# A change to a kernel

A Trainium2 kernel in Tile for eight cores. Each change is traced through the code before it is run; then its result is given, and at the end why.

## The kernel

This version passes the check below.

~~~python
import numpy as np
from concourse import mybir
import concourse.bass as bass
from concourse.bass import RegisterHandles, RuntimeValue
BF = mybir.dt.bfloat16
F32 = mybir.dt.float32
HF = mybir.dt.float16
I32 = mybir.dt.int32
ALU = mybir.AluOpType
ACT = mybir.ActivationFunctionType
ET = mybir.EngineType
AX = mybir.AxisListType
GROUPS = [list(range(8))]
def input_shard_spec():
    eight = ("core_a", "core_b", "hbm")
    return {"L0_attn_x": ("core_a", None, None), "L0_ffn_w1": (eight, None), "L0_ffn_w2": (eight, None),
            "L0_ffn_w3": (eight, None)}
def _tables():
    hd, heads, n = 32, 8, 512
    t = np.linspace(0.0, 1.0, hd // 2).astype(np.float32)
    thetas = np.repeat((1.0 / np.float32(10000.0) ** t).astype(np.float32), 2)
    pos = (np.arange(n, dtype=np.float32)[:, None] * thetas[None, :]).astype(np.float64)
    sin, cos = np.sin(pos), np.cos(pos)
    sins = sin * np.where(np.arange(hd) % 2 == 0, -1.0, 1.0)
    gam = 1.0 - np.exp(np.linspace(np.log(1 / 32), np.log(1 / 64), heads))
    r = np.arange(128)
    gp = gam[:, None] ** r[None, :]
    gm = gam[:, None] ** (-r[None, :].astype(np.float64)) / np.sqrt(hd)
    qk = np.zeros((4, 128, 2, 2, 2, 128))
    kt = np.zeros((4, 128, 3, 2, 8, 32))
    cv = np.zeros((4, 128, 4))
    for i in range(4):
        for p in range(128):
            for g in range(2):
                h, d = g * 4 + p // 32, p % 32
                for cs, tab in enumerate((cos, sins)):
                    qk[i, p, cs, g, 0] = tab[128 * i + r, d] * gp[h]
                    qk[i, p, cs, g, 1] = tab[128 * i + r, d] * gm[h]
        for c in range(3):
            cv[i, :, c] = 0.0 if c < i else -1e30
            if c < i:
                dec = gam[None, :] ** (128 * i - (128 * c + r))[:, None] / np.sqrt(hd)
                for cs, tab in enumerate((cos, sins)):
                    kt[i, :, c, cs] = tab[128 * c:128 * c + 128][:, None, :] * dec[:, :, None]
        cv[i, :, 3] = 1e-5
    cb = np.zeros((128, 512))
    cb[:, 0:128] = np.eye(128)
    cb[:, 128:256] = (r[None, :] >= r[:, None])
    cb[:, 256:384] = (r[None, :] // 32 == r[:, None] // 32)
    cb[:, 384:512] = (r[None, :] == (r[:, None] ^ 1))
    cf = np.zeros((128, 12))
    for h in range(4):
        cf[:, h] = (r // 32 == h)
    for h in range(8):
        cf[:, 4 + h] = 0.25 * (r // 16 == h)
    return (qk.reshape(4 * 128, 1024).astype(np.float16), kt.reshape(4 * 128, 1536).astype(np.float16),
            cv.reshape(4 * 128, 4).astype(np.float32), cb.astype(np.float16), cf.astype(np.float32))
def kernel(tc, ins, outs):
    with tc.manual_schedule():
        _kernel(tc, ins, outs)
def _kernel(tc, ins, outs):
    nc = tc.nc
    out = outs[0]
    V, S, G, T = nc.vector, nc.scalar, nc.gpsimd, nc.tensor
    qk_np, kt_np, cv_np, cb_np, cf_np = _tables()
    qk_d = nc.inline_tensor(qk_np, name="qk_tab")
    kt_d = nc.inline_tensor(kt_np, name="kt_tab")
    cv_d = nc.inline_tensor(cv_np, name="cv_tab")
    cb_d = nc.inline_tensor(cb_np, name="cb_tab")
    cf_d = nc.inline_tensor(cf_np, name="cf_tab")
    with tc.sbuf_pool(name="sb", bufs=1) as P:
        psum = tc.psum_pool(name="ps", bufs=1)
        PS = psum.__enter__()
        def sb(name, shape, dt=HF):
            return P.tile(shape, dt, name=name, tag=name)
        def ps_tp(dt=HF):
            return PS.tile([128, 512 if dt == F32 else 1024], dt, name="tp", tag="tp", bufs=2)
        def ps_mm():
            return PS.tile([128, 2, 512], F32, name="mm", tag="mm", bufs=2)
        def ps_sm():
            return PS.tile([128, 512], F32, name="sm", tag="sm", bufs=2)
        SP = nc.sync
        def wload(eng, dst, name):
            eng.dma_start(out=dst, in_=ins[name].rearrange("(kc p) n -> p kc n", p=128))
        x = ins["L0_attn_x"]
        brow = sb("brow", [1, 8 * 256], BF)
        BQ, BK, BG, BO, LQ, LV, LO = range(7)
        xb = sb("xb", [128, 3, 256], BF)
        cb = sb("cb", [128, 512])
        wq = sb("wq", [128, 2, 256], BF)
        wk = sb("wk", [128, 2, 256], BF)
        wv = sb("wv", [128, 3, 256], BF)
        wg = sb("wg", [128, 2, 256], BF)
        xo = sb("xo", [128, 256], BF)
        qkt = sb("qkt", [128, 2, 512])
        ktab = sb("ktab", [128, 3, 2, 256])
        cv = sb("cv", [128, 4], F32)
        cf = sb("cf", [128, 12], F32)
        gnw = sb("gnw", [128, 256], BF)
        gnb = sb("gnb", [128, 256], BF)
        w12 = sb("w12", [88, 2, 256], BF)
        w3r = sb("w3r", [32, 704], BF)
        wo = sb("wo", [128, 2, 256], BF)
        l1w = {n: sb("l1" + n, [128, 16, 2, 16], BF) for n in ("Wq", "Wk", "Wv")}
        l1wo = sb("l1wo", [128, 2, 256], BF)
        wr = sb("wr", [9, 256], BF)
        weg = sb("weg", [128, 2, 8, 352], BF)
        wsg = sb("wsg", [128, 2, 1408], BF)
        wdn = sb("wdn", [128, 17, 256], BF)
        dum = sb("dum", [128, 1], F32)
        V.memset(dum[:], 0.0)
        zz = sb("zz", [128, 512], BF)
        V.memset(zz[:], 0.0)
        V.memset(wv[:, 2, :], 0.0)
        S.activation(dum[:], dum[:], ACT.Silu)
        SP.dma_start(out=xb[:], in_=x[0, 0:384, :].rearrange("(c p) f -> p c f", p=128))
        S.dma_start(out=cb[:], in_=cb_d[:, :])
        wload(SP, wk[:], "L0_attn_w_k")
        wload(S, wq[:], "L0_attn_w_q")
        wload(SP, wv[:, 0:2, :], "L0_attn_w_v")
        S.dma_start(out=wv[0:1, 2, :], in_=ins["L0_attn_b_v"][:].unsqueeze(0))
        SP.dma_start(out=brow[:, BK * 256:(BK + 1) * 256], in_=ins["L0_attn_b_k"][:].unsqueeze(0))
        SP.dma_start(out=brow[:, BQ * 256:(BQ + 1) * 256], in_=ins["L0_attn_b_q"][:].unsqueeze(0))
        S.dma_start(out=w12[:, 0, :], in_=ins["L0_ffn_w1"][:, :])
        SP.dma_start(out=w12[:, 1, :], in_=ins["L0_ffn_w2"][:, :])
        S.dma_start(out=w3r[:], in_=ins["L0_ffn_w3"][:, :])
        pid = G.partition_id()
        blk = pid % 4
        G.dma_start(out=xo[:], in_=x[0, bass.ds(blk * 128, 128), :])
        G.dma_start(out=cv[:], in_=cv_d[bass.ds(blk * 128, 128), :])
        G.dma_start(out=qkt[:].rearrange("p a b -> p (a b)"), in_=qk_d[bass.ds(blk * 128, 128), :])
        G.dma_start(out=ktab[:].rearrange("p a b c -> p (a b c)"), in_=kt_d[bass.ds(blk * 128, 128), :])
        wload(SP, wg[:], "L0_attn_w_g")
        SP.dma_start(out=brow[:, BG * 256:(BG + 1) * 256], in_=ins["L0_attn_b_g"][:].unsqueeze(0))
        SP.dma_start(out=cf[:], in_=cf_d[:, :])
        SP.dma_start(out=gnw[:], in_=ins["L0_attn_gn_weight"][:].unsqueeze(0).broadcast_to((128, 256)))
        SP.dma_start(out=gnb[:], in_=ins["L0_attn_gn_bias"][:].unsqueeze(0).broadcast_to((128, 256)))
        wload(SP, wo[:], "L0_attn_w_o")
        SP.dma_start(out=brow[:, BO * 256:(BO + 1) * 256], in_=ins["L0_attn_b_o"][:].unsqueeze(0))
        ident = cb[:, 0:128]
        tri = cb[:, 128:256]
        bmask = cb[:, 256:384]
        swp = cb[:, 384:512]
        ones = sb("ones", [1, 128], BF)
        V.memset(ones[:], 1.0)
        onesm = sb("onesm", [128, 128], F32)
        V.memset(onesm[:], 1.0)
        mhalf = sb("mhalf", [128, 1], F32)
        V.memset(mhalf[:], -0.5)
        eps = sb("eps", [128, 1], F32)
        V.memset(eps[:], 1e-5)
        ab = sb("ab", [128, 4], F32)
        V.memset(ab[:], 0.0)
        snd = sb("snd", [128, 544], BF)
        V.memset(snd[:], 0.0)
        va = sb("va", [128, 4, 16, 17])
        V.memset(va[:, :, :, 16:17], 1.0)
        vpid = V.partition_id()
        def warm(n):
            t = ps_tp(F32)
            for _ in range(n):
                T.matmul(t[:], zz[:, 0:128], zz[:], start=True, stop=True)
        def act_set(fn):
            S.activation(dum[:], eps[:], fn)
        def layernorm(psrc, dst, nm, on_act=True):
            st = sb("st" + nm, [128, 6], F32)
            mv = sb("mv" + nm, [128, 2], F32)
            rs = sb("rs" + nm, [128, 1], F32)
            V.bn_stats(st[:], psrc)
            V.bn_aggr(mv[:], st[:])
            if on_act:
                S.activation(rs[:], mv[:, 1:2], ACT.Sqrt, bias=eps[:])
                V.reciprocal(rs[:], rs[:])
                V.tensor_scalar(dst, psrc, mv[:, 0:1], rs[:], ALU.subtract, ALU.mult)
            else:
                V.tensor_scalar(rs[:], mv[:, 1:2], 1.0, 1e-5, ALU.mult, ALU.add)
                G.tensor_tensor(rs[:], rs[:], mhalf[:], ALU.pow)
                V.tensor_scalar(dst, psrc, mv[:, 0:1], rs[:], ALU.subtract, ALU.mult)
        def hview(ap, d=32):
            return ap.rearrange("p (h d) -> p h d", d=d)
        xT = sb("xT", [128, 2, 512], BF)
        xoT = xT[:, :, 384:512]
        warm(6)
        identb = sb("identb", [128, 128], BF)
        V.tensor_copy(identb[:], ident)
        identb = identb[:]
        nidentb = sb("nidentb", [128, 128], BF)
        V.tensor_scalar(nidentb[:], ident, -1.0, None, ALU.mult)
        nidentb = nidentb[:]
        tp = ps_tp(BF)
        for k in range(2):
            for c in range(3):
                T.transpose(tp[:, k * 512 + c * 128:k * 512 + (c + 1) * 128], xb[:, c, k * 128:(k + 1) * 128], identb)
        V.tensor_copy(xT[:, 0, 0:384], tp[:, 0:384])
        V.tensor_copy(xT[:, 1, 0:384], tp[:, 512:896])
        tp2 = ps_tp(BF)
        for k in range(2):
            T.transpose(tp2[:, k * 128:(k + 1) * 128], xo[:, k * 128:(k + 1) * 128], identb)
        V.tensor_copy(xoT, tp2[:, 0:256].rearrange("p (k r) -> p k r", k=2))
        def brw(i, n=1):
            return brow[:, i * 256:(i + 1) * 256].unsqueeze(1).broadcast_to((1, n, 256))
        kmm = ps_mm()
        kps = kmm[:].rearrange("p a b -> p (a b)")
        for c in range(3):
            for k in range(2):
                T.matmul(kps[:, c * 256:(c + 1) * 256], xT[:, k, c * 128:(c + 1) * 128], wk[:, k, :], start=(c != 1 and k == 0), stop=False, skip_group_check=True)
        qkps = ps_sm()
        for g in range(2):
            for t, (wt, bi) in enumerate(((wq, BQ), (wk, BK))):
                o = qkps[:, g * 256 + t * 128:g * 256 + (t + 1) * 128]
                for k in range(2):
                    T.matmul(o, wt[:, k, g * 128:(g + 1) * 128], xoT[:, k, :], start=(g == 0 and t == 0 and k == 0), stop=False, skip_group_check=True)
        for t, bi in ((1, BK), (0, BQ)):
            for g in range(2):
                o = qkps[:, g * 256 + t * 128:g * 256 + (t + 1) * 128]
                T.matmul(o, brow[:, bi * 256 + g * 128:bi * 256 + (g + 1) * 128], ones[:], start=False, stop=True, skip_group_check=True)
        T.matmul(kmm[:, 0, :], ones[:], brw(BK, 2), start=False, stop=True, skip_group_check=True)
        T.matmul(kmm[:, 1, 0:256], ones[:], brw(BK), start=False, stop=True, skip_group_check=True)
        qk16 = sb("qk16", [128, 512])
        S.copy(qk16[:], qkps[:])
        qks = ps_sm()
        T.matmul(qks[:], swp, qk16[:], start=True, stop=True)
        kraw = sb("kraw", [128, 768])
        S.copy(kraw[:], kps[:, 0:768])
        scr = sb("scr", [128, 704], BF)
        for j in range(2):
            S.activation(scr[0:88, 0:256], w12[:, j, :], ACT.Abs, accum_out=ab[0:88, j:j + 1])
        S.activation(scr[0:32, :], w3r[:], ACT.Abs, accum_out=ab[0:32, 2:3])
        wvm = sb("wvm", [128, 24], F32)
        wvc = sb("wvc", [128, 3, 256])
        V.tensor_reduce(wvm[:], wv[:].rearrange("p k (h d) -> p (k h) d", d=32), axis=AX.X, op=ALU.add)
        V.tensor_scalar(wvm[:], wvm[:], 1.0 / 32, None, ALU.mult)
        G.tensor_tensor(wvc[:].rearrange("p k (h d) -> p (k h) d", d=32), wv[:].rearrange("p k (h d) -> p (k h) d", d=32),
                        wvm[:].unsqueeze(2).broadcast_to((128, 24, 32)), ALU.subtract)
        gtile = ps_tp(F32)
        gps = gtile[:, 0:256]
        for k in range(2):
            T.matmul(gps, xoT[:, k, :], wg[:, k, :], start=(k == 0), stop=False)
        T.matmul(gps, ones[:], brw(BG), start=False, stop=True)
        warm(3)
        vmm = ps_mm()
        vps = vmm[:].rearrange("p a b -> p (a b)")
        for c in (3, 2, 0, 1):
            for k in range(2):
                T.matmul(vps[:, c * 256:(c + 1) * 256], xT[:, k, c * 128:(c + 1) * 128], wvc[:, k, :], start=(c in (3, 0) and k == 0), stop=False, skip_group_check=True)
        for b in (1, 0):
            T.matmul(vmm[:, b, :], ones[:], wvc[0:1, 2, :].unsqueeze(1).broadcast_to((1, 2, 256)), start=False, stop=True, skip_group_check=True)
        qkm = sb("qkm", [128, 2, 512])
        V.tensor_tensor(qkm[:, 0], qk16[:], qkt[:, 0], ALU.mult)
        V.tensor_tensor(qkm[:, 1], qks[:], qkt[:, 1], ALU.mult)
        qkT = sb("qkT", [128, 2, 2, 128])
        V.tensor_tensor(qkT[:].rearrange("p g t r -> p (g t r)"), qkm[:, 0], qkm[:, 1], ALU.add)
        qbd = sb("qbd", [128, 2, 4, 128])
        for h in range(4):
            if h < 2:
                V.tensor_scalar(qbd[:, :, h, :], qkT[:, :, 0, :], cf[:, h:h + 1], None, ALU.mult)
            else:
                S.activation(qbd[:, :, h, :], qkT[:, :, 0, :], ACT.Copy, scale=cf[:, h:h + 1])
        V.memset(l1w["Wq"][0:1, 0, 0, 0:1], 0.0)
        for nme in ("Wq", "Wk", "Wv"):
            SP.dma_start(out=l1w[nme][:], in_=ins["L1_attn_" + nme].rearrange("h (p kc) d -> p h kc d", kc=2))
        for j, nme in ((LQ, "L1_attn_bq"), (LV, "L1_attn_bv")):
            SP.dma_start(out=brow[:, j * 256:(j + 1) * 256], in_=ins[nme][:, :].rearrange("h d -> (h d)").unsqueeze(0))
        SP.dma_start(out=brow[:, LO * 256:(LO + 1) * 256], in_=ins["L1_attn_bo"][:].unsqueeze(0))
        wload(SP, l1wo[:], "L1_attn_Wo")
        SP.dma_start(out=wr[0:8, :], in_=ins["L1_ffn_W_router"][:, :])
        SP.dma_start(out=wr[8:9, :], in_=ins["L1_ffn_W_sgate"][:, :])
        SP.dma_start(out=wsg[:], in_=ins["L1_ffn_Ws_gate_up"].rearrange("(kc p) i -> p kc i", p=128))
        sg = sb("sg", [128, 256])
        S.activation(sg[:], gps, ACT.Silu)
        vw = sb("vw", [128, 4, 256])
        for b in (1, 0):
            S.copy(vw[:, 2 * b:2 * b + 2, :].rearrange("p c f -> p (c f)"), vmm[:, b, :])
        vo = vw[:, 3, :]
        ktc = sb("ktc", [128, 3, 256])
        kts = sb("kts", [128, 3, 256])
        kt = (ktc, kts)
        V.tensor_tensor(ktc[:], kraw[:].rearrange("p (c f) -> p c f", c=3), ktab[:, :, 0, :], ALU.mult)
        ksw = kraw[:].rearrange("p (c m two) -> p c m two", c=3, two=2)
        tsw = ktab[:, :, 1, :].rearrange("p c (m two) -> p c m two", two=2)
        dsw = kts[:].rearrange("p c (m two) -> p c m two", two=2)
        for a in range(2):
            G.tensor_tensor(dsw[:, :, :, a], ksw[:, :, :, 1 - a], tsw[:, :, :, a], ALU.mult)
        abe = sb("abe", [128, 8, 4], F32)
        with tc.collective(replica_groups=GROUPS, shared_outs=[abe[:]], sems=1) as cc:
            (recv,) = cc.sems
            inc = cc.remote_dma_broadcast_einops(abe[:], ab[:], remote_sem=recv, repeat="R p f -> S p R f")
            cc.wait_inc(recv, inc, acquire=[abe[:]])
        sgw = sb("sgw", [128, 256])
        sgb = sb("sgb", [128, 256])
        G.tensor_tensor(sgw[:], sg[:], gnw[:], ALU.mult)
        G.tensor_tensor(sgb[:], sg[:], gnb[:], ALU.mult)
        stp = ps_mm()
        for g in range(2):
            T.matmul(stp[:, g, :], qkT[:, g, 1, :], qbd[:, g].rearrange("p h r -> p (h r)"), start=True, stop=True)
        sps = ps_mm()
        for g in range(2):
            for c in range(3):
                for t in range(2):
                    T.matmul(sps[:, g, 0:128], kt[t][:, c, g * 128:(g + 1) * 128], vw[:, c, g * 128:(g + 1) * 128],
                             start=(c == 0 and t == 0), stop=(c == 2 and t == 1))
        gsum = ps_tp(F32)
        T.matmul(gsum[:, 0:32], onesm[:], abe[:].rearrange("p r c -> p (r c)"), start=True, stop=True)
        gs = sb("gs", [128, 4], F32)
        thr = sb("thr", [128, 2, 4], F32)
        pT = sb("pT", [128, 2, 4, 128])
        V.tensor_tensor(pT[:, 0], stp[:, 0, :].rearrange("p (h r) -> p h r", h=4), tri.unsqueeze(1).broadcast_to((128, 4, 128)), ALU.mult)
        praw = sb("praw", [128, 4, 128])
        S.copy(praw[:].rearrange("p h r -> p (h r)"), stp[:, 1, :])
        act_set(ACT.Sqrt)
        sbd = sb("sbd", [128, 2, 128])
        V.tensor_tensor(pT[:, 1], praw[:], tri.unsqueeze(1).broadcast_to((128, 4, 128)), ALU.mult)
        V.tensor_tensor(sbd[:], sps[:, :, 0:128], bmask.unsqueeze(1).broadcast_to((128, 2, 128)), ALU.mult)
        V.tensor_reduce(gs[:], gsum[:, 0:32].rearrange("p (r c) -> p c r", c=4), axis=AX.X, op=ALU.add)
        V.tensor_scalar(thr[:, 0, :], gs[:], 0.5 / 180224, 0.5e-8, ALU.mult, ALU.add)
        V.tensor_scalar(thr[:, 1, :], gs[:], -0.5 / 180224, -0.5e-8, ALU.mult, ALU.add)
        q12 = sb("q12", [88, 2, 2, 256], BF)
        q3 = sb("q3", [32, 2, 704], BF)
        for s_, op in enumerate((ALU.is_gt, ALU.is_lt)):
            for j in range(2):
                V.tensor_scalar(q12[:, s_, j, :], w12[:, j, :], thr[0:88, s_, j:j + 1], None, op)
        ret = ps_mm()
        for g in range(2):
            T.matmul(ret[:, g, 0:128], qkT[:, g, 0, :], sbd[:, g, :], start=True, stop=False, skip_group_check=True)
            for h in range(4):
                T.matmul(ret[:, g, h * 32:(h + 1) * 32], pT[:, g, h, :], vo[:, g * 128 + h * 32:g * 128 + (h + 1) * 32],
                         start=False, stop=(h == 3), skip_group_check=True)
        qtp = ps_tp(F32)
        for j in range(2):
            for k in range(2):
                for s_, idm in enumerate((identb, nidentb)):
                    T.matmul(qtp[:, (j * 2 + k) * 88:(j * 2 + k + 1) * 88], q12[:, s_, j, k * 128:(k + 1) * 128], idm[0:88, 0:88], start=(s_ == 0), stop=(s_ == 1))
        sq = sb("sq", [128, 2, 128], F32)
        ss = sb("ss", [128, 8], F32)
        u0 = sb("u0", [128, 256])
        rv = sb("rv", [128, 256], F32)
        V.tensor_copy(rv[:].rearrange("p (g c) -> p g c", g=2), ret[:, :, 0:128])
        V.tensor_tensor(sq[:].rearrange("p g c -> p (g c)"), rv[:], rv[:], ALU.mult)
        V.tensor_reduce(ss[:], sq[:].rearrange("p g (h d) -> p (g h) d", d=32), axis=AX.X, op=ALU.add)
        for s_, op in enumerate((ALU.is_gt, ALU.is_lt)):
            V.tensor_scalar(q3[:, s_], w3r[:], thr[0:32, s_, 2:3], 0.5, op, ALU.mult)
        V.tensor_tensor(u0[:], rv[:], sgw[:], ALU.mult)
        S.activation(ss[:], ss[:], ACT.Sqrt, bias=eps[:], scale=1.0 / 32)
        S.copy(snd[:, 0:352], qtp[:, 0:352])
        V.reciprocal(ss[:], ss[:])
        gate = sb("gate", [128, 256])
        V.tensor_tensor(hview(gate[:]), hview(u0[:]), ss[:].unsqueeze(2).broadcast_to((128, 8, 32)), ALU.mult)
        def transpose2(src, dst, perm=False):
            t2 = ps_tp()
            for k in range(2):
                T.transpose(t2[:, k * 128:(k + 1) * 128], src[:, k::2] if perm else src[:, k * 128:(k + 1) * 128], ident)
            V.tensor_copy(dst, t2[:, 0:256].rearrange("p (k r) -> p k r", k=2))
        gT = sb("gT", [128, 2, 128])
        aps = ps_sm()
        T.matmul(aps[:, 0:256], identb, xo[:], start=True, stop=False)
        T.matmul(aps[:, 0:256], ones[:], brw(BO), start=False, stop=False)
        warm(2)
        qtq = ps_sm()
        for j in range(6):
            m = 64 if j == 5 else 128
            for s_, idm in enumerate((identb, nidentb)):
                T.matmul(qtq[0:m, j * 32:(j + 1) * 32], q3[:, s_, j * 128:j * 128 + m], idm[0:32, 0:32], start=(s_ == 0), stop=(s_ == 1))
        S.copy(snd[:, 352:512], qtq[:, 0:160])
        S.copy(snd[0:64, 512:544], qtq[0:64, 160:192])
        qall = sb("qall", [128, 8, 544], BF)
        with tc.collective(replica_groups=GROUPS, shared_outs=[qall[:]], sems=2) as cc:
            parts = [(0, 352), (352, 544)]
            incs = [cc.remote_dma_broadcast_einops(qall[:, :, a:b], snd[:, a:b], remote_sem=cc.sems[n], repeat="R p f -> S p R f") for n, (a, b) in enumerate(parts)]
            for n, (a, b) in enumerate(parts):
                cc.wait_inc(cc.sems[n], incs[n], acquire=[qall[:, :, a:b]])
        gtp = ps_tp(F32)
        for k in range(2):
            T.matmul(gtp[:, k * 128:(k + 1) * 128], sgb[:, k * 128:(k + 1) * 128], ident, start=(k == 0), stop=False, skip_group_check=True)
        for k in range(2):
            T.matmul(gtp[:, k * 128:(k + 1) * 128], gate[:, k * 128:(k + 1) * 128], ident, start=False, stop=True, skip_group_check=True)
        V.tensor_copy(gT[:], gtp[:, 0:256].rearrange("p (k r) -> p k r", k=2))
        warm(1)
        for k in range(2):
            T.matmul(aps[:, 0:256], gT[:, k, :], wo[:, k, :], start=False, stop=(k == 1))
        bvt = ps_sm()
        for j, bi in enumerate((LV, LQ)):
            for k in range(2):
                T.matmul(bvt[:, 2 * j + k:2 * j + k + 1], brow[:, bi * 256 + k * 128:bi * 256 + (k + 1) * 128], ones[:, 0:1], start=True, stop=True)
        warm(4)
        x1 = sb("x1", [128, 256])
        layernorm(aps[:, 0:256], x1[:], "a")
        act_set(ACT.Exp)
        bvT = sb("bvT", [128, 2])
        bqc = sb("bqc", [128, 2], F32)
        q12T = sb("q12T", [128, 4, 704], BF)
        for a in range(4):
            (V if a % 2 == 0 else G).tensor_copy(q12T[:, a, :].rearrange("p (r m) -> p r m", r=8), qall[:, :, a * 88:(a + 1) * 88])
        V.memset(weg[0:1, 0, 0, 0:1], 0.0)
        for kc in range(2):
            SP.dma_start(out=weg[:, kc], in_=ins["L1_ffn_We_gate_up"][:, kc * 128:(kc + 1) * 128, :].rearrange("e p i -> p e i"))
        def q12c(k, w, c0, m):
            return q12T[:, w * 2 + k, c0:c0 + m]
        def q3T(j, m):
            return qall[0:m, :, 352 + j * 32:352 + (j + 1) * 32]
        x1T = sb("x1T", [128, 2, 128])
        transpose2(x1, x1T[:])
        V.tensor_copy(bvT[:], bvt[:, 0:2])
        V.tensor_copy(bqc[:], bvt[:, 2:4])
        th = sb("th", [128, 6, 128])
        hid = sb("hid", [128, 6, 128])
        fps = ps_sm()
        T.matmul(fps[:, 0:256], ident, x1[:], start=True, stop=False)
        for hf in range(2):
            h12 = ps_mm()
            for jj in range(3):
                j = hf * 3 + jj
                for w in range(2):
                    m = 64 if j == 5 else 128
                    for k in range(2):
                        T.matmul(h12[0:m, w, jj * 128:(jj + 1) * 128], q12c(k, w, j * 128, m), x1T[:, k, :], start=(k == 0), stop=(k == 1))
            for a, n, m in (((0, 3, 128),) if hf == 0 else ((0, 2, 128), (2, 1, 64))):
                S.activation(th[0:m, hf * 3 + a:hf * 3 + a + n, :], h12[0:m, 0, a * 128:(a + n) * 128].rearrange("p (a b) -> p a b", a=n), ACT.Tanh, scale=0.5)
                V.scalar_tensor_tensor(hid[0:m, hf * 3 + a:hf * 3 + a + n, :], th[0:m, hf * 3 + a:hf * 3 + a + n, :], 1.0,
                                       h12[0:m, 1, a * 128:(a + n) * 128].rearrange("p (a b) -> p a b", a=n), ALU.add, ALU.mult)
        for j in range(6):
            m = 64 if j == 5 else 128
            T.matmul(fps[:, 0:256], hid[0:m, j, :], q3T(j, m), start=False, stop=(j == 5))
        act_set(ACT.Sqrt)
        wrt = ps_tp(BF)
        for k in range(2):
            T.transpose(wrt[:, k * 128:k * 128 + 9], wr[:, k * 128:(k + 1) * 128], identb[0:9, 0:9])
        brt = ps_sm()
        for k in range(2):
            T.matmul(brt[0:1, 256:512], bvT[:, k:k + 1], l1wo[:, k, :], start=(k == 0), stop=False)
        T.matmul(brt[0:1, 256:512], ones[:, 0:1], brow[:, LO * 256:(LO + 1) * 256], start=False, stop=True)
        wrT = sb("wrT", [128, 2, 9], BF)
        brow2 = sb("brow2", [1, 256])
        warm(2)
        x2 = sb("x2", [128, 256])
        l1c = {}
        for nme in ("Wq", "Wk", "Wv"):
            l1c[nme] = sb("l1c" + nme, [128, 2, 256], BF)
            G.tensor_copy(l1c[nme][:].rearrange("p k (h d) -> p h k d", h=16), l1w[nme][:])
        Wq, Wk, Wv = l1c["Wq"], l1c["Wk"], l1c["Wv"]
        layernorm(fps[:, 0:256], x2[:], "b")
        act_set(ACT.Exp)
        x2T = sb("x2T", [128, 2, 128])
        transpose2(x2, x2T[:], perm=True)
        V.tensor_copy(wrT[:], wrt[:, 0:256].rearrange("p (k e) -> p k e", k=2)[:, :, 0:9])
        V.tensor_copy(brow2[:], brt[0:1, 256:512])
        every = sb("every", [128, 8, 256])
        with tc.collective(replica_groups=GROUPS, shared_outs=[every[:]], sems=1) as cc:
            (recv,) = cc.sems
            inc = cc.remote_dma_broadcast_einops(every[:], x2T[:].rearrange("p k r -> p (k r)"), remote_sem=recv, repeat="R p f -> S p R f")
            cc.wait_inc(recv, inc, acquire=[every[:]])
        qps = ps_sm()
        kvo = ps_mm()
        for g in range(2):
            for k in range(2):
                T.matmul(qps[:, g * 128:(g + 1) * 128], Wq[:, k, g * 128:(g + 1) * 128], x2T[:, k, :], start=(k == 0), stop=(k == 1))
        for g in range(2):
            for k in range(2):
                T.matmul(kvo[:, 0, g * 128:(g + 1) * 128], Wk[:, k, g * 128:(g + 1) * 128], x2T[:, k, :], start=(k == 0), stop=(k == 1))
        q1 = sb("q1", [128, 2, 128])
        for g in range(2):
            V.tensor_scalar(q1[:, g, :], qps[:, g * 128:(g + 1) * 128], bqc[:, g:g + 1], None, ALU.add)
        kTo = sb("kTo", [128, 2, 128])
        S.copy(kTo[:], kvo[:, 0, 0:256].rearrange("p (g r) -> p g r", g=2))
        qz = sb("qz", [128, 2, 8, 128])
        for h in range(8):
            if h in (3, 6):
                S.activation(qz[:, :, h, :], q1[:], ACT.Copy, scale=cf[:, 4 + h:5 + h])
            else:
                V.tensor_scalar(qz[:, :, h, :], q1[:], cf[:, 4 + h:5 + h], None, ALU.mult)
        kTg = sb("kTg", [128, 2, 384])
        pr = sb("pr", [128, 4, 16, 128], BF)
        vops = ps_tp(F32)
        for k in range(2):
            T.matmul(vops[:, 0:256], x2T[:, k, :], Wv[:, k, :], start=(k == 0), stop=(k == 1))
        def scores(uu, hf, kTx, bias):
            sp = ps_mm()
            for b in range(2):
                T.matmul(sp[:, b, :], kTx, qz[:, hf, b * 4:(b + 1) * 4, :], start=True, stop=True)
            dst = pr[:, uu, hf * 8:(hf + 1) * 8, :]
            kw = {} if bias is None else {"bias": bias}
            S.activation(dst.rearrange("p (b h) r -> p b (h r)", b=2), sp[:], ACT.Exp, **kw)
        yps = ps_sm()
        T.matmul(yps[:, 0:272], zz[0:1, 0:128], zz[0:1, 128:400], start=True, stop=False, skip_group_check=True)
        ops = ps_sm()
        T.matmul(ops[:, 0:256], ident, x2[:], start=True, stop=False)
        T.matmul(ops[:, 0:256], ones[:], brow2[:], start=False, stop=False)
        def kgather(g):
            kg = ps_tp(F32)
            for k in range(2):
                T.matmul(kg[:, 0:384], Wk[:, k, g * 128:(g + 1) * 128], xg[:, :, k, :], start=(k == 0), stop=(k == 1))
            V.tensor_copy(kTg[:, g, :], kg[:, 0:384])
        scores(3, 0, kTo[:, 0, :], None)
        xg = sb("xg", [128, 3, 2, 128])
        V.tensor_copy(xg[:].rearrange("p r k t -> p r (k t)"), every[:, bass.ds((vpid // 4) * 4, 3), :])
        V.memset(wdn[0:1, 0, 0:1], 0.0)
        SP.dma_start(out=wdn[:, 0:11, :], in_=ins["L1_ffn_We_down"].rearrange("e i h -> (e i) h").rearrange("(ch p) h -> p ch h", p=128))
        SP.dma_start(out=wdn[:, 11:16, :], in_=ins["L1_ffn_Ws_down"][0:640, :].rearrange("(ch p) h -> p ch h", p=128))
        SP.dma_start(out=wdn[0:64, 16, :], in_=ins["L1_ffn_Ws_down"][640:704, :])
        V.tensor_copy(va[:, 3, :, 0:16], hview(vops[:, 0:256], 16))
        kgather(0)
        scores(3, 1, kTo[:, 1, :], None)
        kgather(1)
        def pv(uu, yps):
            for h in range(16):
                T.matmul(yps[:, h * 17:(h + 1) * 17], pr[:, uu, h, :], va[:, uu, h, :], start=False,
                         stop=(uu == 2 and h == 15), skip_group_check=True)
        def vproj(uu):
            vp = ps_tp(F32)
            for k in range(2):
                T.matmul(vp[:, 0:256], xg[:, uu, k, :], Wv[:, k, :], start=(k == 0), stop=(k == 1))
            V.tensor_copy(va[:, uu, :, 0:16], hview(vp[:, 0:256], 16))
        scores(0, 0, kTg[:, 0, 0:128], cv[:, 0:1])
        scores(0, 1, kTg[:, 1, 0:128], cv[:, 0:1])
        vproj(0)
        for hf in range(2):
            dst = pr[:, 3, hf * 8:(hf + 1) * 8, :]
            V.tensor_tensor(dst, dst, tri.unsqueeze(1).broadcast_to((128, 8, 128)), ALU.mult)
        scores(1, 0, kTg[:, 0, 128:256], cv[:, 1:2])
        vproj(1)
        scores(1, 1, kTg[:, 1, 128:256], cv[:, 1:2])
        vproj(2)
        pv(3, yps)
        scores(2, 0, kTg[:, 0, 256:384], cv[:, 2:3])
        pv(0, yps)
        scores(2, 1, kTg[:, 1, 256:384], cv[:, 2:3])
        pv(1, yps)
        pv(2, yps)
        act_set(ACT.Sqrt)
        warm(2)
        ok = sb("ok", [128, 32])
        okc = sb("okc", [128, 1], F32)
        def attention_out(yps, ops, ok):
            rl = sb("rl", [128, 16], F32)
            yv = yps[:, 0:272].rearrange("p (h d) -> p h d", d=17)
            V.reciprocal(rl[:], yv[:, :, 16])
            yn = sb("yn", [128, 256])
            if ok is not None:
                V.tensor_scalar(ok[:, 0:16], yv[:, :, 16], 1e-30, None, ALU.is_gt)
                V.scalar_tensor_tensor(ok[:, 16:32], yv[:, :, 16], 1e30, ok[:, 0:16], ALU.is_lt, ALU.mult, accum_out=okc[:])
            V.tensor_tensor(hview(yn[:], 16), yv[:, :, 0:16], rl[:].unsqueeze(2).broadcast_to((128, 16, 16)), ALU.mult)
            yT = sb("yT", [128, 2, 128])
            transpose2(yn, yT[:])
            for k in range(2):
                T.matmul(ops[:, 0:256], yT[:, k, :], l1wo[:, k, :], start=False, stop=(k == 1))
            warm(4)
            x3 = sb("x3", [128, 256])
            layernorm(ops[:, 0:256], x3[:], "c")
            return x3
        def moe(x3, mps, mid):
            x3T = sb("x3T", [128, 2, 128])
            transpose2(x3, x3T[:])
            rps = ps_tp(F32)
            for k in range(2):
                T.matmul(rps[:, 0:9], x3T[:, k, :], wrT[:, k, :], start=(k == 0), stop=(k == 1))
            lg = sb("lg", [128, 9], F32)
            top = sb("top", [128, 8], F32)
            nmh = sb("nmh", [128, 1], F32)
            tt = sb("tt", [128, 9], F32)
            den = sb("den", [128, 1], F32)
            cw = sb("cw", [128, 9], F32)
            pe = sb("pe", [128, 8], F32)
            rd = sb("rd", [128, 8], F32)
            hm = sb("hm", [128, 2112])
            sl = sb("sl", [128, 2112])
            hT = sb("hT", [128, 17, 128])
            def gate_up(*es):
                for e in es:
                    gu = ps_g()
                    for k in range(2):
                        T.matmul(gu[:, 0:352], x3T[:, k, :], weg[:, k, e, :], start=(k == 0), stop=(k == 1))
                    o = e * 176
                    S.activation(sl[:, o:o + 176], gu[:, 0:176], ACT.Silu)
                    V.scalar_tensor_tensor(hm[:, o:o + 176], sl[:, o:o + 176], cw[:, e:e + 1], gu[:, 176:352], ALU.mult, ALU.mult)
            def shared_up(b):
                gu = [ps_g(), ps_g()]
                for t in range(2):
                    for k in range(2):
                        T.matmul(gu[t][:, 0:352], x3T[:, k, :], wsg[:, k, t * 704 + b * 352:t * 704 + (b + 1) * 352], start=(k == 0), stop=(k == 1))
                o = 1408 + b * 352
                S.activation(sl[:, o:o + 352], gu[0][:, 0:352], ACT.Silu)
                V.scalar_tensor_tensor(hm[:, o:o + 352], sl[:, o:o + 352], cw[:, 8:9], gu[1][:, 0:352], ALU.mult, ALU.mult)
            def hT_t(c0, n):
                t2 = ps_tp()
                for c in range(n):
                    wdt = 64 if c0 + c == 16 else 128
                    T.transpose(t2[0:wdt, c * 128:(c + 1) * 128], hm[:, (c0 + c) * 128:(c0 + c) * 128 + wdt], ident)
                return c0, n, t2
            def hT_c(part, f=S.copy):
                c0, n, t2 = part
                nf = n - 1 if c0 + n == 17 else n
                f(hT[:, c0:c0 + nf, :], t2[:, 0:nf * 128].rearrange("p (c r) -> p c r", c=nf))
                if nf < n:
                    f(hT[0:64, 16, :], t2[0:64, nf * 128:n * 128])
            def down(c0, n):
                for c in range(c0, c0 + n):
                    wdt = 64 if c == 16 else 128
                    T.matmul(mps[:, 0:256], hT[0:wdt, c, :], wdn[0:wdt, c, :], start=False, stop=(c == 10))
            V.tensor_copy(lg[:], rps[:, 0:9])
            V.max(top[:], lg[:, 0:8])
            V.tensor_scalar(nmh[:], top[:, 0:1], -0.5, None, ALU.mult)
            mid()
            S.activation(tt[:, 8:9], lg[:, 8:9], ACT.Tanh, scale=0.5)
            S.activation(tt[:, 0:8], lg[:, 0:8], ACT.Tanh, scale=0.5, bias=nmh[:])
            V.tensor_scalar(cw[:, 8:9], tt[:, 8:9], 0.5, 0.5, ALU.mult, ALU.add)
            V.tensor_scalar(rd[:], tt[:, 0:8], -1.0, 1.0, ALU.mult, ALU.add)
            V.reciprocal(rd[:], rd[:])
            shared_up(0)
            V.scalar_tensor_tensor(pe[:], tt[:, 0:8], 1.0, rd[:], ALU.add, ALU.mult, accum_out=den[:])
            V.reciprocal(den[:], den[:])
            V.scalar_tensor_tensor(cw[:, 0:8], lg[:, 0:8], top[:, 1:2], pe[:], ALU.is_ge, ALU.mult)
            shared_up(1)
            V.tensor_scalar(cw[:, 0:8], cw[:, 0:8], den[:], None, ALU.mult)
            T.matmul(mps[:, 0:256], ident, x3[:], start=True, stop=False)
            gate_up(0, 1)
            p11 = hT_t(11, 2)
            gate_up(2)
            hT_c(p11)
            gate_up(3)
            p13 = hT_t(13, 4)
            gate_up(4)
            hT_c(p13)
            gate_up(5)
            p0 = hT_t(0, 2)
            gate_up(6)
            hT_c(p0)
            down(11, 2)
            gate_up(7)
            p2 = hT_t(2, 3)
            hT_c(p2)
            down(13, 4)
            down(0, 2)
            p5 = hT_t(5, 3)
            hT_c(p5)
            down(2, 3)
            p8 = hT_t(8, 1)
            hT_c(p8)
            p9 = hT_t(9, 2)
            down(5, 3)
            hT_c(p9)
            down(8, 1)
            down(9, 2)
        x3 = attention_out(yps, ops, ok)
        act_set(ACT.Silu)
        psum.__exit__(None, None, None)
        psum = tc.psum_pool(name="ps2", bufs=1, reuse_waits="tile")
        PS = psum.__enter__()
        def ps_tp(dt=HF):
            return PS.tile([128, 512 if dt == F32 else 1024], dt, name="tp", tag="tp", bufs=3)
        def ps_g():
            return PS.tile([128, 512], F32, name="gb", tag="gb", bufs=4)
        mps = PS.tile([128, 512], F32, name="sm", tag="sm", bufs=1)
        okp = ps_tp(F32)
        T.matmul(okp[0:1, 0:1], okc[:], onesm[:, 0:1], start=True, stop=True)
        okf = sb("okf", [1, 1], I32)
        def read_flag():
            V.tensor_copy(okf[:], okp[0:1, 0:1])
        moe(x3, mps, read_flag)
        others = (ET.DVE, ET.PE, ET.Pool, ET.SP)
        act_set(ACT.Sqrt)
        good = [nc.values_load(okf[0:1, 0:1], engines=others, min_val=0, max_val=2048)]
        x4 = sb("x4", [128, 256], BF)
        layernorm(mps[:, 0:256], x4[:], "d")
        good.append(nc.values_load(okf[0:1, 0:1], engines=(ET.Activation,), min_val=0, max_val=2048))
        good = RuntimeValue.of_register_unchecked(RegisterHandles([h for g in good for h in g.val.handles]), min_val=0, max_val=2048)
        with tc.If(good < 2048, preferred_fallthrough_block=False):
            mk = sb("mk", [128, 512], F32)
            for c in range(3):
                V.tensor_copy(mk[:, c * 128:(c + 1) * 128], cv[:, c:c + 1].broadcast_to((128, 128)))
            V.tensor_tensor(mk[:, 384:512], tri, ident, ALU.subtract)
            V.tensor_scalar(mk[:, 384:512], mk[:, 384:512], -1e30, None, ALU.mult)
            sm = sb("smx", [128, 512], F32)
            nm = sb("nmx", [128, 1], F32)
            pm = sb("pmx", [128, 512], BF)
            act_set(ACT.Exp)
            for h in range(16):
                g, hh = h // 8, h % 8
                sc = ps_g()
                T.matmul(sc[:, 0:384], qz[:, g, hh, :], kTg[:, g, :], start=True, stop=True)
                T.matmul(sc[:, 384:512], qz[:, g, hh, :], kTo[:, g, :], start=True, stop=True)
                V.tensor_tensor(sm[:], sc[:], mk[:], ALU.add)
                V.tensor_reduce(nm[:], sm[:], axis=AX.X, op=ALU.max)
                V.tensor_scalar(nm[:], nm[:], -1.0, None, ALU.mult)
                S.activation(pm[:], sm[:], ACT.Exp, bias=nm[:])
                pt = ps_tp(BF)
                for c in range(4):
                    T.transpose(pt[:, c * 128:(c + 1) * 128], pm[:, c * 128:(c + 1) * 128], identb)
                V.tensor_copy(pr[:, :, h, :], pt[:, 0:512].rearrange("p (c r) -> p c r", c=4))
            yps2 = ps_g()
            T.matmul(yps2[:, 0:272], zz[0:1, 0:128], zz[0:1, 128:400], start=True, stop=False, skip_group_check=True)
            for c in (3, 0, 1, 2):
                pv(c, yps2)
            ops2 = ps_g()
            T.matmul(ops2[:, 0:256], ident, x2[:], start=True, stop=False)
            T.matmul(ops2[:, 0:256], ones[:], brow2[:], start=False, stop=False)
            act_set(ACT.Sqrt)
            x3 = attention_out(yps2, ops2, None)
            act_set(ACT.Silu)
            moe(x3, mps, lambda: None)
            act_set(ACT.Sqrt)
            layernorm(mps[:, 0:256], x4[:], "d")
        outr = out.rearrange("b (r p) f -> p (b r) f", p=128)
        fin = sb("fin", [128, 8, 256], BF)
        NP = 2
        w = 128 // NP
        with tc.collective(replica_groups=GROUPS, shared_outs=[fin[:]], sems=NP) as cc:
            incs = [cc.remote_dma_broadcast_einops(fin[n * w:(n + 1) * w], x4[n * w:(n + 1) * w, :], remote_sem=cc.sems[n], repeat="R p f -> S p R f") for n in range(NP)]
            for n in range(NP):
                cc.wait_inc(cc.sems[n], incs[n], acquire=[fin[n * w:(n + 1) * w]])
                (SP if n % 2 == 0 else S).dma_start(out=outr[n * w:(n + 1) * w], in_=fin[n * w:(n + 1) * w])
        psum.__exit__(None, None, None)
~~~

## The check

Each version is built for the chip and then run in the instruction-level simulator with its race detector on. The run must end, and the outputs must be finite and agree with the reference within bounds. A version can fail by a data race, a semaphore race, a deadlock, NaN or inf, wrong values, a read of memory that it has not written, or a refusal by the build. The simulator fills memory that was never written with NaN and refuses most reads of bytes that still belong to an earlier tile. Tile gives a tile its slot at its first write; tiles of one tag take their slots in the order in which the code first writes them, while other ready work may be reordered; a deadlock over slots is found when the kernel is built. The race detector takes semaphore waits and drains, with what follows from them, as order. Queue order serves between TensorE's matmuls and transposes, except in the row-tile case below; on another engine it does not order a compute instruction's write after an earlier compute instruction's read, whatever the distance. It also counts as data races, when nothing orders them, two engines on one PSUM bank and 32-partition quadrant, reads included; two matmuls from different row tiles of one tiling mode into one bank and quadrant; and two Pool instructions in which different Q7 cores both read or both write the same 16 partitions, the cores being counted from each operand's start partition. A wait on an engine's compute instruction covers its earlier compute instructions. Most reads of SBUF or PSUM bytes last written under another tensor's name are refused, padding included.

## Change 1, to the kernel above

~~~diff
--- before.py
+++ after.py
@@ -48,11 +48,9 @@
     cb[:, 128:256] = (r[None, :] >= r[:, None])
     cb[:, 256:384] = (r[None, :] // 32 == r[:, None] // 32)
     cb[:, 384:512] = (r[None, :] == (r[:, None] ^ 1))
-    cf = np.zeros((128, 12))
-    for h in range(4):
-        cf[:, h] = (r // 32 == h)
-    for h in range(8):
-        cf[:, 4 + h] = 0.25 * (r // 16 == h)
+    cf = np.zeros((128, 2))
+    for a in range(2):
+        cf[:, a] = 0.25 * (r // 16 % 2 == a)
     return (qk.reshape(4 * 128, 1024).astype(np.float16), kt.reshape(4 * 128, 1536).astype(np.float16),
             cv.reshape(4 * 128, 4).astype(np.float32), cb.astype(np.float16), cf.astype(np.float32))
 def kernel(tc, ins, outs):
@@ -95,7 +93,7 @@
         qkt = sb("qkt", [128, 2, 512])
         ktab = sb("ktab", [128, 3, 2, 256])
         cv = sb("cv", [128, 4], F32)
-        cf = sb("cf", [128, 12], F32)
+        cf = sb("cf", [128, 2], F32)
         gnw = sb("gnw", [128, 256], BF)
         gnb = sb("gnb", [128, 256], BF)
         w12 = sb("w12", [88, 2, 256], BF)
@@ -250,12 +248,6 @@
         V.tensor_tensor(qkm[:, 1], qks[:], qkt[:, 1], ALU.mult)
         qkT = sb("qkT", [128, 2, 2, 128])
         V.tensor_tensor(qkT[:].rearrange("p g t r -> p (g t r)"), qkm[:, 0], qkm[:, 1], ALU.add)
-        qbd = sb("qbd", [128, 2, 4, 128])
-        for h in range(4):
-            if h < 2:
-                V.tensor_scalar(qbd[:, :, h, :], qkT[:, :, 0, :], cf[:, h:h + 1], None, ALU.mult)
-            else:
-                S.activation(qbd[:, :, h, :], qkT[:, :, 0, :], ACT.Copy, scale=cf[:, h:h + 1])
         V.memset(l1w["Wq"][0:1, 0, 0, 0:1], 0.0)
         for nme in ("Wq", "Wk", "Wv"):
             SP.dma_start(out=l1w[nme][:], in_=ins["L1_attn_" + nme].rearrange("h (p kc) d -> p h kc d", kc=2))
@@ -292,7 +284,9 @@
         G.tensor_tensor(sgb[:], sg[:], gnb[:], ALU.mult)
         stp = ps_mm()
         for g in range(2):
-            T.matmul(stp[:, g, :], qkT[:, g, 1, :], qbd[:, g].rearrange("p h r -> p (h r)"), start=True, stop=True)
+            for h in range(4):
+                rows = slice(32 * h, 32 * h + 32)
+                T.matmul(stp[:, g, h * 128:(h + 1) * 128], qkT[rows, g, 1, :], qkT[rows, g, 0, :], start=True, stop=True)
         sps = ps_mm()
         for g in range(2):
             for c in range(3):
@@ -401,6 +395,8 @@
         transpose2(x1, x1T[:])
         V.tensor_copy(bvT[:], bvt[:, 0:2])
         V.tensor_copy(bqc[:], bvt[:, 2:4])
+        bqo = sb("bqo", [128, 2], F32)
+        V.tensor_scalar(bqo[:], bqc[:], cf[:, 1:2], None, ALU.mult)
         th = sb("th", [128, 6, 128])
         hid = sb("hid", [128, 6, 128])
         fps = ps_sm()
@@ -441,8 +437,6 @@
         act_set(ACT.Exp)
         x2T = sb("x2T", [128, 2, 128])
         transpose2(x2, x2T[:], perm=True)
-        V.tensor_copy(wrT[:], wrt[:, 0:256].rearrange("p (k e) -> p k e", k=2)[:, :, 0:9])
-        V.tensor_copy(brow2[:], brt[0:1, 256:512])
         every = sb("every", [128, 8, 256])
         with tc.collective(replica_groups=GROUPS, shared_outs=[every[:]], sems=1) as cc:
             (recv,) = cc.sems
@@ -453,20 +447,17 @@
         for g in range(2):
             for k in range(2):
                 T.matmul(qps[:, g * 128:(g + 1) * 128], Wq[:, k, g * 128:(g + 1) * 128], x2T[:, k, :], start=(k == 0), stop=(k == 1))
+            for k in range(2):
+                T.matmul(kvo[:, 0, g * 128:(g + 1) * 128], Wk[:, k, g * 128:(g + 1) * 128], x2T[:, k, :], start=(k == 0), stop=(k == 1))
+        qz = sb("qz", [128, 2, 2, 128])
+        kTo = sb("kTo", [128, 2, 128])
         for g in range(2):
-            for k in range(2):
-                T.matmul(kvo[:, 0, g * 128:(g + 1) * 128], Wk[:, k, g * 128:(g + 1) * 128], x2T[:, k, :], start=(k == 0), stop=(k == 1))
-        q1 = sb("q1", [128, 2, 128])
-        for g in range(2):
-            V.tensor_scalar(q1[:, g, :], qps[:, g * 128:(g + 1) * 128], bqc[:, g:g + 1], None, ALU.add)
-        kTo = sb("kTo", [128, 2, 128])
-        S.copy(kTo[:], kvo[:, 0, 0:256].rearrange("p (g r) -> p g r", g=2))
-        qz = sb("qz", [128, 2, 8, 128])
-        for h in range(8):
-            if h in (3, 6):
-                S.activation(qz[:, :, h, :], q1[:], ACT.Copy, scale=cf[:, 4 + h:5 + h])
-            else:
-                V.tensor_scalar(qz[:, :, h, :], q1[:], cf[:, 4 + h:5 + h], None, ALU.mult)
+            q = qps[:, g * 128:(g + 1) * 128]
+            V.tensor_scalar(qz[:, g, 0, :], q, bqc[:, g:g + 1], cf[:, 0:1], ALU.add, ALU.mult)
+            S.activation(qz[:, g, 1, :], q, ACT.Identity, bias=bqo[:, g:g + 1], scale=cf[:, 1:2])
+            S.copy(kTo[:, g, :], kvo[:, 0, g * 128:(g + 1) * 128])
+        V.tensor_copy(wrT[:], wrt[:, 0:256].rearrange("p (k e) -> p k e", k=2)[:, :, 0:9])
+        V.tensor_copy(brow2[:], brt[0:1, 256:512])
         kTg = sb("kTg", [128, 2, 384])
         pr = sb("pr", [128, 4, 16, 128], BF)
         vops = ps_tp(F32)
@@ -474,32 +465,33 @@
             T.matmul(vops[:, 0:256], x2T[:, k, :], Wv[:, k, :], start=(k == 0), stop=(k == 1))
         def scores(uu, hf, kTx, bias):
             sp = ps_mm()
-            for b in range(2):
-                T.matmul(sp[:, b, :], kTx, qz[:, hf, b * 4:(b + 1) * 4, :], start=True, stop=True)
+            for j in range(4):
+                rows = slice(32 * j, 32 * j + 32)
+                T.matmul(sp[:, j // 2, (j % 2) * 256:(j % 2 + 1) * 256], kTx[rows], qz[rows, hf], start=True, stop=True)
             dst = pr[:, uu, hf * 8:(hf + 1) * 8, :]
             kw = {} if bias is None else {"bias": bias}
             S.activation(dst.rearrange("p (b h) r -> p b (h r)", b=2), sp[:], ACT.Exp, **kw)
         yps = ps_sm()
         T.matmul(yps[:, 0:272], zz[0:1, 0:128], zz[0:1, 128:400], start=True, stop=False, skip_group_check=True)
+        def kgather(c):
+            kg = ps_tp(F32)
+            for g in range(2):
+                for k in range(2):
+                    T.matmul(kg[:, g * 128:(g + 1) * 128], Wk[:, k, g * 128:(g + 1) * 128], xg[:, c, k, :], start=(k == 0), stop=(k == 1))
+            V.tensor_copy(kTg[:, :, c * 128:(c + 1) * 128], kg[:, 0:256].rearrange("p (g r) -> p g r", g=2))
+        scores(3, 0, kTo[:, 0, :], None)
+        scores(3, 1, kTo[:, 1, :], None)
         ops = ps_sm()
         T.matmul(ops[:, 0:256], ident, x2[:], start=True, stop=False)
         T.matmul(ops[:, 0:256], ones[:], brow2[:], start=False, stop=False)
-        def kgather(g):
-            kg = ps_tp(F32)
-            for k in range(2):
-                T.matmul(kg[:, 0:384], Wk[:, k, g * 128:(g + 1) * 128], xg[:, :, k, :], start=(k == 0), stop=(k == 1))
-            V.tensor_copy(kTg[:, g, :], kg[:, 0:384])
-        scores(3, 0, kTo[:, 0, :], None)
         xg = sb("xg", [128, 3, 2, 128])
         V.tensor_copy(xg[:].rearrange("p r k t -> p r (k t)"), every[:, bass.ds((vpid // 4) * 4, 3), :])
         V.memset(wdn[0:1, 0, 0:1], 0.0)
         SP.dma_start(out=wdn[:, 0:11, :], in_=ins["L1_ffn_We_down"].rearrange("e i h -> (e i) h").rearrange("(ch p) h -> p ch h", p=128))
         SP.dma_start(out=wdn[:, 11:16, :], in_=ins["L1_ffn_Ws_down"][0:640, :].rearrange("(ch p) h -> p ch h", p=128))
         SP.dma_start(out=wdn[0:64, 16, :], in_=ins["L1_ffn_Ws_down"][640:704, :])
+        kgather(0)
         V.tensor_copy(va[:, 3, :, 0:16], hview(vops[:, 0:256], 16))
-        kgather(0)
-        scores(3, 1, kTo[:, 1, :], None)
-        kgather(1)
         def pv(uu, yps):
             for h in range(16):
                 T.matmul(yps[:, h * 17:(h + 1) * 17], pr[:, uu, h, :], va[:, uu, h, :], start=False,
@@ -510,12 +502,14 @@
                 T.matmul(vp[:, 0:256], xg[:, uu, k, :], Wv[:, k, :], start=(k == 0), stop=(k == 1))
             V.tensor_copy(va[:, uu, :, 0:16], hview(vp[:, 0:256], 16))
         scores(0, 0, kTg[:, 0, 0:128], cv[:, 0:1])
+        kgather(1)
         scores(0, 1, kTg[:, 1, 0:128], cv[:, 0:1])
         vproj(0)
         for hf in range(2):
             dst = pr[:, 3, hf * 8:(hf + 1) * 8, :]
             V.tensor_tensor(dst, dst, tri.unsqueeze(1).broadcast_to((128, 8, 128)), ALU.mult)
         scores(1, 0, kTg[:, 0, 128:256], cv[:, 1:2])
+        kgather(2)
         vproj(1)
         scores(1, 1, kTg[:, 1, 128:256], cv[:, 1:2])
         vproj(2)
@@ -628,15 +622,15 @@
             p2 = hT_t(2, 3)
             hT_c(p2)
             down(13, 4)
-            down(0, 2)
             p5 = hT_t(5, 3)
             hT_c(p5)
-            down(2, 3)
             p8 = hT_t(8, 1)
+            down(0, 2)
             hT_c(p8)
             p9 = hT_t(9, 2)
+            hT_c(p9)
+            down(2, 3)
             down(5, 3)
-            hT_c(p9)
             down(8, 1)
             down(9, 2)
         x3 = attention_out(yps, ops, ok)
@@ -675,8 +669,9 @@
             for h in range(16):
                 g, hh = h // 8, h % 8
                 sc = ps_g()
-                T.matmul(sc[:, 0:384], qz[:, g, hh, :], kTg[:, g, :], start=True, stop=True)
-                T.matmul(sc[:, 384:512], qz[:, g, hh, :], kTo[:, g, :], start=True, stop=True)
+                rows = slice(hh // 2 * 32, hh // 2 * 32 + 32)
+                T.matmul(sc[:, 0:384], qz[rows, g, hh % 2, :], kTg[rows, g, :], start=True, stop=True)
+                T.matmul(sc[:, 384:512], qz[rows, g, hh % 2, :], kTo[rows, g, :], start=True, stop=True)
                 V.tensor_tensor(sm[:], sc[:], mk[:], ALU.add)
                 V.tensor_reduce(nm[:], sm[:], axis=AX.X, op=ALU.max)
                 V.tensor_scalar(nm[:], nm[:], -1.0, None, ALU.mult)
~~~

### Trace

1. The hunks in order:
 - `_tables`: `cf` shrinks from 12 to 2 columns, `0.25 * (r // 16 % 2 == a)`; the tile `cf` becomes [128, 2].
 - `qbd` and its masking go; `stp` is written by eight matmuls over 32-row slices of `qkT`.
 - `bqo` [128, 2] F32 is added. The copies to `wrT` and `brow2` move from before the `every` collective to after the `qz` writes.
 - `qz` becomes [128, 2, 2, 128]; `q1` goes; V, then S, read `qps` per g. `kvo` matmuls interleave with `qps`.
 - `scores` uses four 32-row matmuls into the two banks of `sp` (tag mm).
 - `kgather` goes per chunk c (tag tp); `scores(3, 1)`, `ops` and the `va[:, 3]` copy move.
 - `moe`: the order of `down` and `hT_c` changes.
 - Fallback: `sc` matmuls take 32-row slices.

2. Table values. Column a of `cf` is 0.25 where (r//16)%2 is a. Head h of a half occupies rows 16h to 16h+15, so heads 2j and 2j+1 fill rows 32j to 32j+31 with a = 0 and 1. Remaining uses of `cf` are `cf[:, 0:1]` and `cf[:, 1:2]`, within two columns. The DMA matches [128, 2].

3. `qz` arithmetic. V gives (q + bq)·cf0. S gives q·cf1 + `bqo`, with `bqo` = bq·cf1. Both are the old masked product. `bqo` is written on V from `bqc` and `cf` before S reads it, all under their own names. Output is HF in SBUF, with pointer operands in SBUF as the activation unit takes them. V and S both read the `qps` bank, but they are within one tensor, where same-bank pairs of two engines are serialised.

4. Arithmetic of `scores`, j = 0, 1, 3. For j = 0, `kTx[0:32]` and `qz[0:32, hf]` give columns 0:256 of bank 0, heads 0 and 1. For j = 1, rows 32:64 give columns 256:512 of bank 0, heads 2 and 3. For j = 3, rows 96:128 give columns 256:512 of bank 1, heads 6 and 7. The exp reads heads 0-3 from bank 0 and 4-7 from bank 1. The mapping holds, and N = 256 fits a bank.

5. Arithmetic of `stp`. For g = 0, h = 2, rows 64:96 hold head 2 of k and q, and the product lands in columns 256:384. The old `qbd` zeroed the other heads' rows, so the sum is equal. Start partitions 0, 32, 64 and 96 are legal row positions. Both operands share the start partition.

6. Does each `start=True` spoil an earlier block of the bank? Each block is one matmul with start and stop. The Trainium skill's PSUM page says that only the bits are cleared, not data, and nothing accumulates later in these blocks. Values survive for orderly execution.

7. Is orderly execution given? Take `stp`, g = 0. The matmul h = 0 has contraction rows 0:32, so row tile (32 rows × 128 columns) at row 0; it writes partitions 0-127, bytes 0-511 of bank 0 of the tile. The next instruction on TensorE, h = 1, has rows 32:64, row tile at 32, same tiling mode, and writes partitions 0-127, bytes 512-1023 of that same 2 KiB bank. All four quadrants are shared. h = 3 writes bytes 1536-2047 of it. Disjoint columns do not help, since the pair is judged by bank and quadrant.

8. Which line could order the two? Both are on TensorE, both write one tile, and neither reads the other's output. No instruction of another engine lies between them, and no wait is written. Generated dependencies between two TensorE writes amount to queue order only, and that order does not serve across row tiles. The Trainium skill's PSUM page states that different row tiles cannot access one bank at the same time, that software has to synchronise them, and that the overlap raises a collision or gives silently wrong sums. Its TensorE page describes such tiles starting about 4 ns apart, so they overlap. Before the change each bank of `stp` had one full 128-row matmul, so no such pair existed. The pair is unordered.

9. Same question for `scores`. Trip (3, 0): j = 0 (rows 0:32) and j = 1 (rows 32:64) both write bank 0 of `sp`; j = 2 and 3 (rows 64:96, 96:128) both write bank 1. Nothing intervenes within a pair. The last trip, (2, 1), repeats this. Between j = 1 and j = 2 the bank differs, so that pair is harmless. Eight calls each add two unordered pairs.

10. Fallback `sc`. For head h, both matmuls use the same rows, hence one row tile, where queue order serves. The next head writes another `gb` tile, in another bank until a slot returns after its V reader. This part closes.

11. Slots with the moved copies. Tag tp has two buffers: `wrt` holds one, `warm(2)` takes the other, and `transpose2(x2)` takes the warm one after it. The `wrT` copy still precedes `vops`, so `wrt` is freed in time. Tag sm: `brt` holds one, `qps` follows `fps`; the `brow2` copy precedes `yps`, and `ops` follows the readers of `qps`. No cycle appears. `brow2` is written before the `ops` matmul reads it.

12. `kgather(c)`. For c = 0, two groups write columns 0:128 and 128:256 of one bank with 128-row matmuls; group 0 is complete before group 1 starts. The copy fills `kTg[:, :, 0:128]`. c = 0 comes before `scores(0, 0)`, c = 1 before `scores(1, 0)` and c = 2 before `scores(2, 0)`. `xg` is written before `kgather(0)`. `kTg` is complete before the fallback.

13. `moe` order. `hT_c(p0)` comes before `down(0, 2)`, `hT_c(p2)` before `down(2, 3)`, `hT_c(p9)` before `down(9, 2)`. Chunk 10 is still the last, carrying the stop. Tag tp has three buffers, and in the order written at most one part is pending. Nothing fails here.

14. Weighing. Arithmetic, slots, operand legality and moved copies hold up. The unordered pairs of steps 7 to 9 exist on every schedule, since the matmuls are adjacent on one queue and no other engine separates them. The first met is `stp`, h = 0 against h = 1. The forecast is a data race by PSUM bank between row tiles, ahead of any comparison of values.

Verdict before the run: it fails with a data race (chance of passing: 4 in 100).

### Result

The version failed with a data race.

~~~text
concourse.bass_interp.WorkerRaceCondition: Worker process crashed during simulation: 1 (exit code 1), 2 (exit code 1), 3 (exit code 1), 4 (exit code 1), 5 (exit code 1), 6 (exit code 1), 7 (exit code 1), 8 (exit code 1)
Worker 1 raised bass_rust.PsumBankConflict: PSUM bank conflict (core 0): PE WRITE(mm_290) and the earlier PE WRITE(mm_290) both use PSUM bank 2, partitions 0-31, and nothing orders them: the earlier instruction is PE instruction #104 and engine PE is only synchronized with PE instructions through #70. PSUM collision: two Tensor Engine matmuls from different row tiles (stationary operands at SBUF partitions 0 and 32, tiling mode 32x128) write the same PSUM bank quadrant (partitions 0-127 and 0-127) without ordering. The PE array runs different row tiles of one tiling mode concurrently; on trn2  [cut]
Prior Instruction I-291 :  PE Matmult wait:S[Activation_88]>=3 out=[dt.float32@mm_290_set:[[1024, 128], [1, 128]]] in=[dt.float16@qkT_257_set:[[512, 32], [1, 128]], dt.float16@qkT_257_set+128:[[512, 32], [1, 128]]] start_tensor_calc=True stop_tensor_calc=True tile_size=(32, 128) tile_position=(0, 0) ldweights=False  layer=timed_kernel
Current Instruction I-292 :  PE Matmult out=[dt.float32@mm_290_set+128:[[1024, 128], [1, 128]]] in=[dt.float16@qkT_257_set+16384:[[512, 32], [1, 128]], dt.float16@qkT_257_set+16512:[[512, 32], [1, 128]]] start_tensor_calc=True stop_tensor_calc=True tile_size=(32, 128) tile_position=(32, 0) ldweights=False  layer=timed_kernel
Prior Instruction Traceback:
File "kernel.py", line 58, in kernel
_kernel(tc, ins, outs)
File "kernel.py", line 289, in _kernel
T.matmul(stp[:, g, h * 128:(h + 1) * 128], qkT[rows, g, 1, :], qkT[rows, g, 0, :], start=True, stop=True)
~~~

## Trying a fix

Steps 7 and 8 found this: `mm_290` is `stp`, and I-291 and I-292 are its h = 0 and h = 1 matmuls at partitions 0 and 32, mode 32x128, both in PSUM bank 2. Step 9 names the same slip in `scores`. A repair needs one bank per row tile.

~~~diff
--- before.py
+++ after.py
@@ -283,9 +283,14 @@
         G.tensor_tensor(sgw[:], sg[:], gnw[:], ALU.mult)
         G.tensor_tensor(sgb[:], sg[:], gnb[:], ALU.mult)
-        stp = ps_mm()
-        for g in range(2):
-            for h in range(4):
-                rows = slice(32 * h, 32 * h + 32)
-                T.matmul(stp[:, g, h * 128:(h + 1) * 128], qkT[rows, g, 1, :], qkT[rows, g, 0, :], start=True, stop=True)
+        stp = [ps_mm(), ps_mm()]
+        for h in range(4):
+            rows = slice(32 * h, 32 * h + 32)
+            for g in range(2):
+                T.matmul(stp[h // 2][:, h % 2, g * 128:(g + 1) * 128], qkT[rows, g, 1, :], qkT[rows, g, 0, :], start=True, stop=True)
+        pT = sb("pT", [128, 2, 4, 128])
+        for h in range(2):
+            V.tensor_tensor(pT[:, 0, 2 * h:2 * h + 2, :], stp[0][:, h, 0:256].rearrange("p (g r) -> p g r", g=2), tri.unsqueeze(1).broadcast_to((128, 2, 128)), ALU.mult)
+        praw = sb("praw", [128, 4, 128])
+        S.copy(praw[:].rearrange("p (h g) r -> p h (g r)", h=2), stp[1][:, :, 0:256])
         sps = ps_mm()
         for g in range(2):
@@ -298,8 +303,4 @@
         gs = sb("gs", [128, 4], F32)
         thr = sb("thr", [128, 2, 4], F32)
-        pT = sb("pT", [128, 2, 4, 128])
-        V.tensor_tensor(pT[:, 0], stp[:, 0, :].rearrange("p (h r) -> p h r", h=4), tri.unsqueeze(1).broadcast_to((128, 4, 128)), ALU.mult)
-        praw = sb("praw", [128, 4, 128])
-        S.copy(praw[:].rearrange("p h r -> p (h r)"), stp[:, 1, :])
         act_set(ACT.Sqrt)
         sbd = sb("sbd", [128, 2, 128])
@@ -318,5 +319,5 @@
             T.matmul(ret[:, g, 0:128], qkT[:, g, 0, :], sbd[:, g, :], start=True, stop=False, skip_group_check=True)
             for h in range(4):
-                T.matmul(ret[:, g, h * 32:(h + 1) * 32], pT[:, g, h, :], vo[:, g * 128 + h * 32:g * 128 + (h + 1) * 32],
+                T.matmul(ret[:, g, h * 32:(h + 1) * 32], pT[:, h // 2, h % 2 * 2 + g, :], vo[:, g * 128 + h * 32:g * 128 + (h + 1) * 32],
                          start=False, stop=(h == 3), skip_group_check=True)
         qtp = ps_tp(F32)
@@ -464,10 +465,14 @@
         for k in range(2):
             T.matmul(vops[:, 0:256], x2T[:, k, :], Wv[:, k, :], start=(k == 0), stop=(k == 1))
-        def scores(uu, hf, kTx, bias):
+        def slot(h):
+            return h % 8 // 2 * 4 + h // 8 * 2 + h % 2
+        def scores(uu, jj, kTx, bias):
             sp = ps_mm()
-            for j in range(4):
+            for b in range(2):
+                j = 2 * jj + b
                 rows = slice(32 * j, 32 * j + 32)
-                T.matmul(sp[:, j // 2, (j % 2) * 256:(j % 2 + 1) * 256], kTx[rows], qz[rows, hf], start=True, stop=True)
-            dst = pr[:, uu, hf * 8:(hf + 1) * 8, :]
+                for f in range(2):
+                    T.matmul(sp[:, b, f * 256:(f + 1) * 256], kTx[rows, f], qz[rows, f], start=True, stop=True)
+            dst = pr[:, uu, jj * 8:(jj + 1) * 8, :]
             kw = {} if bias is None else {"bias": bias}
             S.activation(dst.rearrange("p (b h) r -> p b (h r)", b=2), sp[:], ACT.Exp, **kw)
@@ -480,6 +485,6 @@
                     T.matmul(kg[:, g * 128:(g + 1) * 128], Wk[:, k, g * 128:(g + 1) * 128], xg[:, c, k, :], start=(k == 0), stop=(k == 1))
             V.tensor_copy(kTg[:, :, c * 128:(c + 1) * 128], kg[:, 0:256].rearrange("p (g r) -> p g r", g=2))
-        scores(3, 0, kTo[:, 0, :], None)
-        scores(3, 1, kTo[:, 1, :], None)
+        scores(3, 0, kTo[:], None)
+        scores(3, 1, kTo[:], None)
         ops = ps_sm()
         T.matmul(ops[:, 0:256], ident, x2[:], start=True, stop=False)
@@ -495,5 +500,5 @@
         def pv(uu, yps):
             for h in range(16):
-                T.matmul(yps[:, h * 17:(h + 1) * 17], pr[:, uu, h, :], va[:, uu, h, :], start=False,
+                T.matmul(yps[:, h * 17:(h + 1) * 17], pr[:, uu, slot(h), :], va[:, uu, h, :], start=False,
                          stop=(uu == 2 and h == 15), skip_group_check=True)
         def vproj(uu):
@@ -502,20 +507,20 @@
                 T.matmul(vp[:, 0:256], xg[:, uu, k, :], Wv[:, k, :], start=(k == 0), stop=(k == 1))
             V.tensor_copy(va[:, uu, :, 0:16], hview(vp[:, 0:256], 16))
-        scores(0, 0, kTg[:, 0, 0:128], cv[:, 0:1])
+        scores(0, 0, kTg[:, :, 0:128], cv[:, 0:1])
         kgather(1)
-        scores(0, 1, kTg[:, 1, 0:128], cv[:, 0:1])
+        scores(0, 1, kTg[:, :, 0:128], cv[:, 0:1])
         vproj(0)
         for hf in range(2):
             dst = pr[:, 3, hf * 8:(hf + 1) * 8, :]
             V.tensor_tensor(dst, dst, tri.unsqueeze(1).broadcast_to((128, 8, 128)), ALU.mult)
-        scores(1, 0, kTg[:, 0, 128:256], cv[:, 1:2])
+        scores(1, 0, kTg[:, :, 128:256], cv[:, 1:2])
         kgather(2)
         vproj(1)
-        scores(1, 1, kTg[:, 1, 128:256], cv[:, 1:2])
+        scores(1, 1, kTg[:, :, 128:256], cv[:, 1:2])
         vproj(2)
         pv(3, yps)
-        scores(2, 0, kTg[:, 0, 256:384], cv[:, 2:3])
+        scores(2, 0, kTg[:, :, 256:384], cv[:, 2:3])
         pv(0, yps)
-        scores(2, 1, kTg[:, 1, 256:384], cv[:, 2:3])
+        scores(2, 1, kTg[:, :, 256:384], cv[:, 2:3])
         pv(1, yps)
         pv(2, yps)
@@ -680,5 +685,5 @@
                 for c in range(4):
                     T.transpose(pt[:, c * 128:(c + 1) * 128], pm[:, c * 128:(c + 1) * 128], identb)
-                V.tensor_copy(pr[:, :, h, :], pt[:, 0:512].rearrange("p (c r) -> p c r", c=4))
+                V.tensor_copy(pr[:, :, slot(h), :], pt[:, 0:512].rearrange("p (c r) -> p c r", c=4))
             yps2 = ps_g()
             T.matmul(yps2[:, 0:272], zz[0:1, 0:128], zz[0:1, 128:400], start=True, stop=False, skip_group_check=True)
~~~

Each bank of `stp` and `sp` now takes matmuls from one row tile only, where queue order serves. The two `stp` tiles fill both mm slots; their readers stand before `sps`, so no slot cycle arises. `slot` maps 16 heads onto 16 places, and `pv` and the fallback use it too. The PSUM total stays at eight banks. The risks are a wrong head place or a fault elsewhere in the change that this one hid; both look small. Chance of passing: 85 in 100.

The patched version passed the check.

The pass confirms the cure for both `stp` and `scores`: each bank of a tile now takes one row tile, on the simulator, as the patched version was not run on a chip. "A repair needs one bank per row tile" is too strong, since a real wait between the row tiles would also serve. Given up is an overlap: with both mm slots held by the two `stp` tiles, `sps` waits until one of them has been read. The fallback's `slot` edit is not proven by itself.

## Why change 1 failed

The rule that decides the case is on the Trainium skill's PSUM page: different row tiles may not write one bank and quadrant at once, and software has to order them. Queue order does not. Before the change, the masked copies in `qbd` and `qz` kept each of these products a full 128-row matmul, so `stp` and `sp` had no second row tile.

A chip would be harmed: the same page measured error 1004 at four or more fp32 columns per matmul, and these write 128.

The trace in hindsight. The forecast was right. Step 8 decided it, with step 7 counting the bank; both hold. Step 9's pairs in `scores` were not reached in the failing run; the patched version no longer has them, since each bank there takes one row group. The failing version was built, so the build accepted the slots of step 11, where a deadlock over slots would have been found. That run ended in `stp`, before values could be compared. The patched version then passed with the masked `qz` of step 3 and the `moe` order of step 13 as the change wrote them, while the layouts of steps 4 and 5 had been rearranged.

To carry over. When a full 128-row matmul is split into 32-row slices of its operands, list the PSUM bank and partitions each slice writes; slices from different row tiles of one tiling mode, adjacent in the queue or not, need different banks, disjoint 32-partition quadrants, or an actual wait or an explicit drain between them. Disjoint columns of one bank are not enough.
